# A change to a kernel

A Trainium2 kernel in Tile for eight cores. Each change is traced through the code before it is run; then its result is given, and at the end why.

## The inputs

From the reference program:

~~~python
kernel_name = 'mk_prb_d1_jaxref_r8_0222c1'
~~~

The reference program's inputs, by name, type and shape, before any split over the cores:

~~~text
L0_attn_q_input: bfloat16 [4, 512, 256]
L0_attn_Wq: bfloat16 [256, 256]
L0_attn_bq: bfloat16 [256]
L0_attn_Wk: bfloat16 [16, 256]
L0_attn_bk: bfloat16 [16]
L0_attn_Wv: bfloat16 [16, 256]
L0_attn_bv: bfloat16 [16]
L0_attn_Wo: bfloat16 [256, 256]
L0_attn_bo: bfloat16 [256]
L0_ffn_w_router: bfloat16 [256, 32]
L0_ffn_corr_bias: bfloat16 [32]
L0_ffn_gate_w: bfloat16 [32, 256, 176]
L0_ffn_up_w: bfloat16 [32, 256, 176]
L0_ffn_down_w: bfloat16 [32, 176, 256]
L0_ffn_sh_gate_w: bfloat16 [256, 352]
L0_ffn_sh_up_w: bfloat16 [256, 352]
L0_ffn_sh_down_w: bfloat16 [352, 256]
~~~

## The kernel

This version passes the check below.

~~~python
import concourse.bass as bass
import concourse.tile as tile
from concourse import mybir
from concourse.masks import make_identity
BF = mybir.dt.bfloat16
F32 = mybir.dt.float32
ALU = mybir.AluOpType
ACT = mybir.ActivationFunctionType
AX = mybir.AxisListType
T = 512
NT = 4
D = 256
E = 32
EL = 16
M = 176
NH = 8
JG = 11
JR = 2 * JG
JT = JR + 2
SAFE2 = 4900.0
ALL8 = [list(range(8))]
PE, DVE, ACTE, POOL, SP = (mybir.EngineType.PE, mybir.EngineType.DVE, mybir.EngineType.Activation, mybir.EngineType.Pool, mybir.EngineType.SP)
def input_shard_spec():
    b = ("core_a", "core_b")
    return {
        "L0_attn_q_input": (b, None, None),
        "L0_attn_Wq": ("hbm", None),
        "L0_attn_bq": ("hbm",),
        "L0_attn_Wo": (None, "hbm"),
        "L0_ffn_gate_w": ("hbm", None, None),
        "L0_ffn_up_w": ("hbm", None, None),
        "L0_ffn_down_w": ("hbm", None, None),
        "L0_ffn_sh_gate_w": (None, "hbm"),
        "L0_ffn_sh_up_w": (None, "hbm"),
        "L0_ffn_sh_down_w": ("hbm", None),
    }
def kernel(tc, ins, outs):
    nc = tc.nc
    out = outs[0]
    x_d = ins["L0_attn_q_input"]
    with (
        tc.sbuf_pool(name="const", bufs=1) as cp,
        tc.sbuf_pool(name="wts", bufs=1) as wp,
        tc.sbuf_pool(name="act", bufs=1) as ap,
        tc.sbuf_pool(name="small", bufs=1) as sp,
        tc.sbuf_pool(name="work", bufs=4) as kp,
        tc.manual_schedule(),
    ):
        ident = cp.tile([128, 128], BF, name="ident")
        make_identity(nc, ident[:])
        ones = cp.tile([128, 128], BF, name="ones")
        nc.vector.memset(ones[:], 1.0)
        bq_r = wp.tile([1, 2, 4, 32], BF, name="bq_r")
        bk_r = wp.tile([1, 4, 32], BF, name="bk_r")
        nc.vector.memset(bq_r[:], 0.0)
        nc.vector.memset(bk_r[:], 0.0)
        nc.vector.memset(bk_r[:, :, 16:17], 1.0)
        x_sb = ap.tile([128, NT, D], BF, name="x_sb")
        xr = x_d[0, :, :].rearrange("(n p) d -> p n d", p=128)
        wq_sb = wp.tile([128, D], BF, name="wq_sb")
        wkv_sb = wp.tile([32, D], BF, name="wkv_sb")
        wr = wp.tile([128, 2, E], BF, name="wr")
        gw = wp.tile([128, 2, EL, M], BF, name="gw")
        uw = wp.tile([128, 2, EL, M], BF, name="uw")
        dw = wp.tile([128, JT, D], BF, name="dw")
        cbias = wp.tile([128, E], BF, name="cbias")
        wo_sb = wp.tile([128, 2, 128], BF, name="wo_sb")
        bo_b = wp.tile([128, D], BF, name="bo_b")
        nc.sync.dma_start(out=x_sb[:, 0:2, :], in_=xr[:, 0:2, :])
        nc.scalar.dma_start(out=x_sb[:, 2:4, :], in_=xr[:, 2:4, :])
        nc.sync.dma_start(out=wq_sb[:], in_=ins["L0_attn_Wq"][:, :])
        nc.scalar.dma_start(out=wkv_sb[0:16, :], in_=ins["L0_attn_Wk"][:, :])
        nc.gpsimd.dma_start(out=wkv_sb[16:32, :], in_=ins["L0_attn_Wv"][:, :])
        nc.gpsimd.dma_start(out=bq_r[:, :, :, 0:16], in_=ins["L0_attn_bq"][:].rearrange("(o s j d) -> o (s j) d", o=1, s=2, j=4))
        nc.gpsimd.dma_start(out=bk_r[:, :, 0:16], in_=ins["L0_attn_bk"][:].unsqueeze(0).unsqueeze(0).broadcast_to([1, 4, 16]))
        nc.scalar.preload_act_table_set("natural_log_exp_and_others")
        sgw = wp.tile([128, 2, M], BF, name="sgw")
        suw = wp.tile([128, 2, M], BF, name="suw")
        bv_b = wp.tile([128, 17], BF, name="bv_b")
        def ffn_load(w, nm, g, k):
            nc.sync.dma_start(out=w[:, k, g * 8 : (g + 1) * 8, :],
                              in_=ins[nm][g * 8 : (g + 1) * 8, :, :].rearrange("e (p k) m -> k p e m", k=2)[k])
        nc.sync.dma_start(out=sgw[:], in_=ins["L0_ffn_sh_gate_w"][:, :].rearrange("(p k) m -> p k m", k=2))
        nc.sync.dma_start(out=suw[:], in_=ins["L0_ffn_sh_up_w"][:, :].rearrange("(p k) m -> p k m", k=2))
        ffn_load(gw, "L0_ffn_gate_w", 0, 0)
        nc.sync.dma_start(out=wr[:], in_=ins["L0_ffn_w_router"][:, :].rearrange("(p k) e -> p k e", k=2))
        nc.sync.dma_start(out=bv_b[:, 0:16], in_=ins["L0_attn_bv"][:].partition_broadcast(128))
        ffn_load(gw, "L0_ffn_gate_w", 0, 1)
        nc.sync.dma_start(out=cbias[:], in_=ins["L0_ffn_corr_bias"][:].partition_broadcast(128))
        ffn_load(uw, "L0_ffn_up_w", 0, 0)
        ffn_load(uw, "L0_ffn_up_w", 0, 1)
        nc.sync.dma_start(out=wo_sb[:], in_=ins["L0_attn_Wo"][:, :].rearrange("(n p) h -> p n h", p=128))
        nc.sync.dma_start(out=bo_b[:], in_=ins["L0_attn_bo"][:].partition_broadcast(128))
        for w, nm in ((gw, "L0_ffn_gate_w"), (uw, "L0_ffn_up_w")):
            for k in range(2):
                ffn_load(w, nm, 1, k)
        for g in range(2):
            nc.sync.dma_start(out=dw[:, g * JG : (g + 1) * JG, :],
                              in_=ins["L0_ffn_down_w"][g * 8 : (g + 1) * 8, :, :].rearrange("e m h -> (e m) h").rearrange("(p j) h -> p j h", j=JG))
        nc.sync.dma_start(out=dw[:, JR, :], in_=ins["L0_ffn_sh_down_w"][0:128, :])
        nc.gpsimd.memset(dw[:, JR + 1, :], 0.0)
        nc.sync.dma_start(out=dw[0:48, JR + 1, :], in_=ins["L0_ffn_sh_down_w"][128:176, :])
        wqT = wp.tile([128, 2, 2, 4, 32], BF, name="wqT")
        wkT = wp.tile([128, 2, 4, 32], BF, name="wkT")
        wvT = wp.tile([128, 2, 17], BF, name="wvT")
        eps = sp.tile([128, 1], F32, name="eps")
        nc.vector.memset(wqT[:], 0.0)
        nc.vector.memset(bv_b[:, 16:17], 1.0)
        nc.vector.memset(eps[:], 1e-5)
        nc.vector.memset(wkT[:], 0.0)
        nc.vector.memset(wvT[:], 0.0)
        kz = ap.tile([128, 4, T], BF, name="kz")
        kf = ap.tile([128, T], BF, name="kf")
        hsel = sp.tile([128, 4], BF, name="hsel")
        nc.gpsimd.memset(hsel[:], 0.0)
        for j in range(4):
            nc.gpsimd.memset(hsel[32 * j : 32 * j + 32, j : j + 1], 1.0)
        nmask = cp.tile([128, 128], F32, name="nmask")
        nc.gpsimd.memset(nmask[:], 0.0)
        nc.gpsimd.affine_select(out=nmask[:], in_=nmask[:], pattern=[[-1, 128]], base=0, channel_multiplier=1,
                                compare_op=ALU.is_gt, fill=-1e30)
        mpad = ap.tile([128, NT, 4, 32], BF, name="mpad")
        nc.gpsimd.memset(mpad[:], 0.0)
        shw = wp.tile([128, 2, 128], BF, name="shw")
        nc.gpsimd.memset(shw[:], 0.0)
        nc.gpsimd.tensor_copy(out=shw[:, :, 0:48], in_=sgw[:, :, 128:176])
        nc.gpsimd.tensor_copy(out=shw[:, :, 64:112], in_=suw[:, :, 128:176])
        pid = nc.gpsimd.partition_id()
        e_lo = (pid % 2) * EL
        stats = sp.tile([128, NT, 6], F32, name="stats")
        mv = sp.tile([128, NT, 2], F32, name="mv")
        rstd = sp.tile([128, NT], F32, name="rstd")
        xn = ap.tile([128, NT, D], BF, name="xn")
        xnT = ap.tile([128, 2, T], BF, name="xnT")
        xT = ap.tile([128, 2, T], BF, name="xT")
        qT = ap.tile([128, 2, T], BF, name="qT")
        sq = ap.tile([128, 3, T], BF, name="sq")
        v1 = ap.tile([128, NT, 17], BF, name="v1")
        woT = wp.tile([128, D], BF, name="woT")
        bcol = sp.tile([128, 3], F32, name="bcol")
        lgs = sp.tile([128, NT + 1, E], F32, name="lgs")
        flag = sp.tile([128, 1], mybir.dt.int32, name="flag")
        at = ap.tile([128, NT, 128], BF, name="at")
        hT = ap.tile([128, JT, T], BF, name="hT")
        nc.gpsimd.memset(hT[:, JR + 1, :], 0.0)
        cB = ap.tile([128, 2, T], BF, name="cB")
        mrow = sp.tile([128, NT, 4], F32, name="mrow")
        def square(eng, i, t):
            eng.tensor_tensor(out=sq[:, i, :], in0=t, in1=t, op=ALU.mult)
        with tc.psum_pool(name="ps_p", bufs=1) as pp:
            xn_ps = [pp.tile([128, 2, 2, 128], BF, name=f"xn_ps{m}", tag="ab"[m]) for m in range(2)]
            warm = pp.tile([128, T], F32, name="warm", tag="c")
            xt_ps = [pp.tile([128, 2, 2, 128], BF, name="xt_ps0", tag="d")]
            b_ps = pp.tile([128, 3], F32, name="b_ps", tag="e")
            q0 = [None, pp.tile([128, 256], F32, name="q0_ps1", tag="f")]
            xt_ps.append(pp.tile([128, 2, 2, 128], BF, name="xt_ps1", tag="g"))
            w_ps = pp.tile([128, 2, 256], BF, name="w_ps", tag="h")
            def warmup(n):
                for i in range(n):
                    nc.tensor.matmul(warm[:], lhsT=ones[:], rhs=ones[:].unsqueeze(1).broadcast_to([128, 4, 128]), start=True, stop=True)
            def xt(m):
                for n in (2 * m, 2 * m + 1):
                    for k in range(2):
                        nc.tensor.transpose(xt_ps[m][:, n % 2, k, :], x_sb[:, n, k::2], ident[:])
            def xtcopy(m):
                nc.vector.tensor_copy(
                    out=xT[:, :, m * 256 : (m + 1) * 256].rearrange("p k (n t) -> p n k t", n=2), in_=xt_ps[m][:])
            def rs(m):
                r2 = rstd[:, 2 * m : 2 * m + 2]
                nc.scalar.activation(out=r2, in_=mv[:, 2 * m : 2 * m + 2, 1], func=ACT.Ln, bias=eps[:])
                nc.scalar.activation(out=r2, in_=r2, func=ACT.Exp, scale=-0.5)
            def xnorm(m):
                for n in (2 * m, 2 * m + 1):
                    nc.vector.tensor_scalar(out=xn[:, n, :], in0=x_sb[:, n, :], scalar1=mv[:, n, 0:1], scalar2=rstd[:, n : n + 1],
                                            op0=ALU.subtract, op1=ALU.mult)
            def xnt(m):
                for n in (2 * m, 2 * m + 1):
                    for k in range(2):
                        nc.tensor.transpose(xn_ps[m][:, n % 2, k, :], xn[:, n, k::2], ident[:])
                nc.vector.tensor_copy(
                    out=xnT[:, :, m * 256 : (m + 1) * 256].rearrange("p k (n t) -> p n k t", n=2), in_=xn_ps[m][:])
            def kcopy(eng, m, t):
                o = kf[:, m * 256 : (m + 1) * 256]
                if eng is nc.scalar:
                    nc.scalar.activation(out=o, in_=t, func=ACT.Identity, bias=bcol[:, 2:3])
                else:
                    eng.tensor_scalar(out=o, in0=t, scalar1=bcol[:, 2:3], scalar2=None, op0=ALU.add)
            def qcopy(eng, s, lo, hi, t):
                if eng is nc.scalar:
                    nc.scalar.activation(out=qT[:, s, lo:hi], in_=t, func=ACT.Identity, scale=0.25, bias=bcol[:, s : s + 1])
                else:
                    eng.tensor_scalar(out=qT[:, s, lo:hi], in0=t, scalar1=0.25, scalar2=bcol[:, s : s + 1], op0=ALU.mult, op1=ALU.add)
            def proj(t, w, lo, hi):
                for k in range(2):
                    nc.tensor.matmul(t, lhsT=w[:, k].rearrange("p j d -> p (j d)"), rhs=xnT[:, k, lo:hi], start=(k == 0), stop=(k == 1))
            warmup(5)
            for m in range(2):
                for n in (2 * m, 2 * m + 1):
                    nc.vector.bn_stats(out=stats[:, n, :], in_=x_sb[:, n, :])
                for n in (2 * m, 2 * m + 1):
                    nc.vector.bn_aggr(out=mv[:, n, :], in_=stats[:, n, :])
            xt(0)
            rs(0)
            rs(1)
            warmup(1)
            for k in range(2):
                nc.tensor.transpose(w_ps[:, k, 0:128], wq_sb[:, k::2], ident[:])
                nc.tensor.transpose(w_ps[:, k, 128:160], wkv_sb[:, k::2], ident[0:32, 0:32])
            xt(1)
            xnorm(0)
            nc.vector.tensor_copy(out=wkT[:, :, :, 0:16], in_=w_ps[:, :, 128:144].unsqueeze(2).broadcast_to([128, 2, 4, 16]))
            nc.scalar.copy(out=wqT[:, :, :, :, 0:16].rearrange("p k s j d -> p k (s j) d"),
                           in_=w_ps[:, :, 0:128].rearrange("p k (a d) -> p k a d", d=16))
            nc.scalar.preload_act_table_set("exp_and_others")
            xnorm(1)
            warmup(1)
            xnt(0)
            for s in range(2):
                nc.tensor.matmul(b_ps[:, s : s + 1], lhsT=bq_r[:, s, :, :].rearrange("o j d -> o (j d)"), rhs=ones[0:1, 0:1], start=True, stop=True)
            nc.tensor.matmul(b_ps[:, 2:3], lhsT=bk_r[:].rearrange("o j d -> o (j d)"), rhs=ones[0:1, 0:1], start=True, stop=True)
            nc.vector.tensor_scalar(out=bcol[:, 0:2], in0=b_ps[:, 0:2], scalar1=0.25, scalar2=None, op0=ALU.mult)
            nc.vector.tensor_copy(out=bcol[:, 2:3], in_=b_ps[:, 2:3])
            xnt(1)
            k0_ps = pp.tile([128, 256], F32, name="k0_ps", tag="a")
            k1_ps = pp.tile([128, 256], F32, name="k1_ps", tag="c")
            q0[0] = pp.tile([128, 256], F32, name="q0_ps0", tag="e")
            proj(k0_ps[:], wkT, 0, 256)
            proj(q0[0][:], wqT[:, :, 0], 0, 256)
            proj(k1_ps[:], wkT, 256, T)
            proj(q0[1][:], wqT[:, :, 0], 256, T)
            qcopy(nc.scalar, 0, 0, 256, q0[0][:])
            qcopy(nc.scalar, 0, 256, T, q0[1][:])
            kcopy(nc.vector, 0, k0_ps[:])
            kcopy(nc.vector, 1, k1_ps[:])
            nc.vector.tensor_copy(out=wvT[:, :, 0:16], in_=w_ps[:, :, 144:160])
            xtcopy(0)
            xtcopy(1)
            square(nc.gpsimd, 0, qT[:, 0, :])
        with (
            tc.psum_pool(name="ps_st", bufs=2, reuse_waits="tile") as pst,
            tc.psum_pool(name="ps_f", bufs=3, reuse_waits="tile") as pf,
            tc.psum_pool(name="ps_o", bufs=1, reuse_waits="tile") as po,
        ):
            def ab(s, pair):
                return [[(hh, c, s, 2 * pair + hh, sb) for c, sb in cb for hh in range(2)] for cb in (((0, 0),), ((0, 1), (384, 3)))]
            UNITS = []
            for pair in range(2):
                UNITS += ab(0, pair)
                UNITS.append([(hh, s * 256, s, 2 * pair + hh, 2) for s in range(2) for hh in range(2)])
            UNITS += [ab(1, pair)[i] for i in range(2) for pair in range(2)]
            PV_AT = {5: (0, 0), 7: (0, 1), 10: (1, 0), 11: (1, 1)}
            REDO = ab(0, 0) + ab(0, 1) + [[(j // 2, j % 2 * 256, 0, j, 2) for j in range(4)]]
            REDO_PV_AT = {6: (0, 0), 7: (0, 1)}
            qTf = qT[:].rearrange("p s t -> p (s t)")
            q1 = pf.tile([128, T], F32, name="q1_ps", tag="f")
            def logits():
                t = po.tile([128, T], F32, name="lg_ps", tag="o")
                lg = t[:, 0 : (NT + 1) * E].rearrange("p (n e) -> p n e", e=E)
                v_ps = t[:, 192 : 192 + NT * 17].rearrange("p (n d) -> p n d", d=17)
                for n in range(NT):
                    for k in range(2):
                        nc.tensor.matmul(v_ps[:, n, :], lhsT=xnT[:, k, n * 128 : (n + 1) * 128], rhs=wvT[:, k, :], start=(k == 0), stop=(k == 1))
                for k in range(2):
                    nc.tensor.matmul(lg[:, NT, :], lhsT=ones[:], rhs=wr[:, k, :], start=(k == 0), stop=(k == 1))
                for n in range(NT):
                    for k in range(2):
                        nc.tensor.matmul(lg[:, n, :], lhsT=xT[:, k, n * 128 : (n + 1) * 128], rhs=wr[:, k, :], start=(k == 0), stop=(k == 1))
                nc.vector.tensor_tensor(out=v1[:], in0=v_ps, in1=bv_b[:].unsqueeze(1).broadcast_to([128, NT, 17]), op=ALU.add)
                nc.vector.tensor_copy(out=lgs[:], in_=lg)
                square(nc.vector, 1, qT[:, 1, :])
                square(nc.vector, 2, kf[:])
            def first():
                p = newp(UNITS[0])
                for lo, hi in ((0, 256), (256, T)):
                    st = pst.tile([128, 2, T], F32, name="st", tag="st")
                    for hh in range(2):
                        r = slice(32 * hh, 32 * hh + 32)
                        nc.tensor.matmul(st[:, hh, lo:hi], lhsT=kf[r, 0:128], rhs=qT[r, 0, lo:hi], start=True, stop=True, skip_group_check=True)
                    nc.scalar.activation(out=p[:, :, lo:hi], in_=st[:, :, lo:hi], func=ACT.Exp)
                    if lo == 0:
                        proj(q1[:], wqT[:, :, 1], 0, T)
                        qcopy(nc.vector, 1, 0, T, q1[:])
                mask(UNITS[0], p)
            pu = {}
            def scores(unit, reg):
                if reg is None:
                    whole = pst.tile([128, 2, T], F32, name="st", tag="st")
                    st = [whole[:, hh, :] for hh in range(2)]
                else:
                    st = [pf.tile([128, T], F32, name=f"s{hh}_ps", tag="f")[:] for hh in range(2)]
                for hh, c, s, j, sb in unit:
                    w = T - 128 * sb
                    if reg is None:
                        r = slice(32 * j, 32 * j + 32)
                        nc.tensor.matmul(st[hh][:, c : c + w], lhsT=kf[r, sb * 128 : (sb + 1) * 128], rhs=qT[r, s, sb * 128 :],
                                         start=True, stop=True, skip_group_check=True)
                    else:
                        nc.tensor.matmul(st[hh][:, c : c + w], lhsT=kz[:, j, sb * 128 : (sb + 1) * 128],
                                         rhs=qTf[:, bass.ds(reg * T + sb * 128, w)], start=True, stop=True, skip_group_check=True)
                return (whole[:], st) if reg is None else (None, st)
            def newp(unit):
                p = kp.tile([128, 2, T], BF, name="p", tag="p", bufs=8)
                for hh, c, s, j, sb in unit:
                    pu[s, j, sb] = p[:, hh, c : c + T - 128 * sb]
                return p
            def mask(unit, p):
                p = p[:].rearrange("p h (a t) -> p h a t", a=4)
                cs = sorted({c // 128 for _, c, _, _, _ in unit})
                for a in (slice(0, 4, 2),) if cs == [0, 2] else cs:
                    d = p[:, :, a, :]
                    nc.gpsimd.affine_select(out=d, in_=d, pattern=[[0, 2], [0, 2], [1, 128]] if cs == [0, 2] else [[0, 2], [1, 128]], base=0,
                                            channel_multiplier=-1, compare_op=ALU.is_gt, fill=0.0)
            def pv(s, j, o):
                for n in range(NT):
                    for sb in range(n + 1):
                        nc.tensor.matmul(o[:, j, n, :], lhsT=pu[s, j, sb][:, (n - sb) * 128 : (n - sb + 1) * 128], rhs=v1[:, sb, :],
                                         start=(sb == 0), stop=(sb == n))
            def norm(s, o):
                den = kp.tile([128, 4, NT, 1], F32, name="den")
                nc.vector.tensor_scalar(out=den[:], in0=o[:, :, :, 16:17], scalar1=1e-37, scalar2=None, op0=ALU.max)
                nc.vector.reciprocal(out=den[:], in_=den[:])
                nc.vector.tensor_tensor(out=at[:, :, bass.ds(s * 64, 64)].rearrange("p n (h d) -> p h n d", d=16), in0=o[:, :, :, 0:16],
                                        in1=den[:].broadcast_to([128, 4, NT, 16]), op=ALU.mult)
            def row_max(s):
                for n in range(NT):
                    w = (n + 1) * 128
                    nh = min(4, T // w)
                    for j in range(0, 4, nh):
                        t = po.tile([128, T], F32, name="s_ps", tag="o")
                        tv = t[:, 0 : nh * w].rearrange("p (j s) -> p j s", j=nh)
                        nc.tensor.matmul(tv, lhsT=qTf[:, bass.ds(s * T + n * 128, 128)], rhs=kz[:, j : j + nh, 0:w], start=True, stop=True)
                        nc.vector.tensor_tensor(out=tv[:, :, w - 128 : w], in0=tv[:, :, w - 128 : w],
                                                in1=nmask[:].unsqueeze(1).broadcast_to([128, nh, 128]), op=ALU.add)
                        nc.vector.tensor_reduce(out=mrow[:, n, j : j + nh], in_=tv, axis=AX.X, op=ALU.max, negate=True)
                    if n == 0:
                        nc.vector.memset(mrow[0:1, 0, :], 0.0)
                    nc.vector.tensor_copy(out=mpad[:, n, :, 16:17], in_=mrow[:, n, :].unsqueeze(2))
                t = po.tile([128, T], BF, name="mt_ps", tag="o")
                for n in range(NT):
                    nc.tensor.transpose(t[:, n * 128 : (n + 1) * 128], mpad[:, n, :, :].rearrange("p j d -> p (j d)"), ident[:])
                qs = qTf[:, bass.ds(s * T, T)]
                nc.vector.tensor_tensor(out=qs, in0=qs, in1=t[:], op=ALU.add)
            b2 = sp.tile([128, 128], BF, name="b2")
            nc.gpsimd.memset(b2[:], 0.0)
            def bound():
                qn = po.tile([128, NT, 3, 4], F32, name="qn_ps", tag="o")
                for n in range(NT):
                    for s in (0, 1):
                        nc.tensor.matmul(qn[:, n, s, :], lhsT=sq[:, s, n * 128 : (n + 1) * 128], rhs=hsel[:], start=True, stop=True)
                    nc.tensor.matmul(qn[:, n, 2, 0:1], lhsT=sq[:, 2, n * 128 : (n + 1) * 128], rhs=hsel[:, 0:1], start=True, stop=True)
                yield
                nc.vector.tensor_reduce(out=b2[:, 0:1], in_=qn[:, :, 0:2, :], axis=AX.XYZ, op=ALU.max)
                nc.vector.tensor_reduce(out=b2[:, 32:33], in_=qn[:, :, 2, 0:1], axis=AX.XY, op=ALU.max)
                yield
                br = po.tile([128, 128], F32, name="br_ps", tag="o")
                nc.tensor.matmul(br[:], lhsT=b2[:], rhs=ident[:], start=True, stop=True)
                yield
                b1 = sp.tile([128, 2], F32, name="b1")
                nc.vector.tensor_reduce(out=b1[0:33, 0:1], in_=br[0:33, :], axis=AX.X, op=ALU.max)
                nc.vector.tensor_tensor(out=b1[0:1, 1:2], in0=b1[0:1, 0:1], in1=b1[32:33, 0:1], op=ALU.mult)
                nc.vector.tensor_scalar(out=flag[0:1, :], in0=b1[0:1, 1:2], scalar1=SAFE2, scalar2=None, op0=ALU.is_le)
                yield
            r1 = sp.tile([128, NT, E], F32, name="r1")
            msk = sp.tile([128, NT, E], F32, name="msk")
            sc = sp.tile([128, NT, E], F32, name="sc")
            sfc = sp.tile([128, NT, E], F32, name="sfc")
            cmb = sp.tile([128, NT, EL], BF, name="cmb")
            def router():
                nc.gpsimd.tensor_tensor(out=r1[:], in0=lgs[:, NT, :].unsqueeze(1).broadcast_to([128, NT, E]),
                                                in1=mv[:, :, 0:1].broadcast_to([128, NT, E]), op=ALU.mult)
                nc.gpsimd.tensor_tensor(out=r1[:], in0=lgs[:, 0:NT, :], in1=r1[:], op=ALU.subtract)
                nc.gpsimd.tensor_tensor(out=r1[:], in0=r1[:], in1=rstd[:].unsqueeze(2).broadcast_to([128, NT, E]), op=ALU.mult)
                yield
                nc.scalar.activation(out=sc[:], in_=r1[:], func=ACT.Tanh, scale=0.5)
                yield
                nc.gpsimd.tensor_scalar(out=sc[:], in0=sc[:], scalar1=0.5, scalar2=0.5, op0=ALU.mult, op1=ALU.add)
                nc.gpsimd.tensor_tensor(out=sfc[:], in0=sc[:], in1=cbias[:].unsqueeze(1).broadcast_to([128, NT, E]), op=ALU.add)
                yield
                v4 = sfc[:].rearrange("p n (g a b) -> p (n g) a b", a=2, b=2)
                mx = sp.tile([128, NT * 8, 2], F32, name="mx")
                mn = sp.tile([128, NT * 8, 2], F32, name="mn")
                gs = sp.tile([128, NT * 8], F32, name="gs")
                nc.vector.tensor_tensor(out=mx[:], in0=v4[:, :, :, 0], in1=v4[:, :, :, 1], op=ALU.max)
                nc.vector.tensor_tensor(out=mn[:], in0=v4[:, :, :, 0], in1=v4[:, :, :, 1], op=ALU.min)
                nc.vector.tensor_tensor(out=mn[:], in0=mx[:], in1=mn[:], op=ALU.add)
                nc.vector.tensor_tensor(out=gs[:], in0=mx[:, :, 0], in1=mx[:, :, 1], op=ALU.add)
                nc.vector.tensor_tensor(out=mn[:, :, 0], in0=mn[:, :, 0], in1=mn[:, :, 1], op=ALU.max)
                nc.vector.tensor_tensor(out=gs[:], in0=gs[:], in1=mn[:, :, 0], op=ALU.max)
                yield
                t8 = sp.tile([128, NT, 8], F32, name="t8")
                for n in range(NT):
                    nc.vector.max(out=t8[:, n, :], in_=gs[:, n * 8 : (n + 1) * 8])
                pen = sp.tile([128, NT, 8], F32, name="pen")
                gs3 = gs[:].rearrange("p (n g) -> p n g", g=8)
                nc.vector.tensor_tensor(out=pen[:], in0=gs3, in1=t8[:, :, 3:4].broadcast_to([128, NT, 8]), op=ALU.is_lt)
                yield
                nc.vector.scalar_tensor_tensor(
                    out=msk[:].rearrange("p n (g a) -> p (n g) a", a=4),
                    in0=pen[:].rearrange("p n g -> p (n g)").unsqueeze(2).broadcast_to([128, NT * 8, 4]), scalar=-1e30,
                    in1=sfc[:].rearrange("p n (g a) -> p (n g) a", a=4), op0=ALU.mult, op1=ALU.add)
                t8b = sp.tile([128, NT, 8], F32, name="t8b")
                for n in range(NT):
                    nc.vector.max(out=t8b[:, n, :], in_=msk[:, n, :])
                nc.vector.tensor_tensor(out=msk[:], in0=msk[:], in1=t8b[:, :, 5:6].broadcast_to([128, NT, E]), op=ALU.is_ge)
                yield
            def cols(w, jt, k):
                if jt < JR:
                    g, j = divmod(jt, JG)
                    return w[:, k, g * 8 : (g + 1) * 8, :].rearrange("p e m -> p (e m)")[:, j::JG]
                return (sgw if w is gw else suw)[:, k, 0:128]
            def gate_up(jt, wide=False):
                if wide:
                    st = pst.tile([128, 2, T], F32, name="st", tag="st")
                g = st[:, 0, :] if wide else pf.tile([128, T], F32, name="g_ps", tag="f")[:]
                if jt == JT - 1:
                    for k in range(2):
                        nc.tensor.matmul(g, lhsT=shw[:, k, :], rhs=xnT[:, k, :], start=(k == 0), stop=(k == 1))
                    yield g[0:48, :]
                    yield g[0:48, :], g[64:112, :]
                    return
                for k in range(2):
                    nc.tensor.matmul(g, lhsT=cols(gw, jt, k), rhs=xnT[:, k, :], start=(k == 0), stop=(k == 1))
                yield g
                u = st[:, 1, :] if wide else pf.tile([128, T], F32, name="u_ps", tag="f")[:]
                for k in range(2):
                    nc.tensor.matmul(u, lhsT=cols(uw, jt, k), rhs=xnT[:, k, :], start=(k == 0), stop=(k == 1))
                yield g, u
            def early_tanh(jt, g):
                r = 128 if jt < JT - 1 else 48
                e = kp.tile([128, T], F32, name="eg", tag="eg", bufs=2)
                nc.scalar.activation(out=e[0:r, :], in_=g, func=ACT.Tanh, scale=0.5)
                return e[0:r, :]
            def early_half(jt, e, g):
                nc.vector.scalar_tensor_tensor(out=e, in0=e, scalar=1.0, in1=g, op0=ALU.add, op1=ALU.mult)
            def early_mul(jt, e, u):
                r = 128 if jt < JT - 1 else 48
                nc.vector.scalar_tensor_tensor(out=hT[0:r, jt, :], in0=e, scalar=0.5, in1=u, op0=ALU.mult, op1=ALU.mult)
            def attend(units, pv_at, fill=None, reg=None):
                for u in range(len(units) + 3):
                    if u == 0 and reg is None:
                        first()
                    elif u < len(units):
                        whole, st = scores(units[u], reg)
                        p = newp(units[u])
                        if reg is None:
                            nc.scalar.activation(out=p[:], in_=whole, func=ACT.Exp)
                        else:
                            for hh in range(2):
                                nc.scalar.activation(out=p[:, hh, :], in_=st[hh], func=ACT.Exp)
                        mask(units[u], p)
                    if u in pv_at:
                        s, pair = pv_at[u]
                        if pair == 0:
                            o = po.tile([128, 4, NT, 17], F32, name="o_ps", tag="o")
                        for hh in range(2):
                            pv(s, 2 * pair + hh, o)
                        if pair == 1:
                            norm(s if reg is None else reg, o)
                    if fill:
                        fill(u)
            gens, th, rt, bd = {}, {}, router(), bound()
            def gate(jt, *between):
                gens[jt] = gate_up(jt)
                g = next(gens[jt])
                for step in between:
                    next(step)
                th[jt] = early_tanh(jt, g)
                early_half(jt, th[jt], g)
            def up(jt, *between):
                u = next(gens[jt])[1]
                for step in between:
                    next(step)
                early_mul(jt, th[jt], u)
            ahead = {}
            def rows_gate(jt):
                ahead[jt] = gate_up(jt, wide=jt % 3 != 2)
                next(ahead[jt])
            def rows_up(jt):
                ahead[jt] = next(ahead[jt])
            def rows_pe(jt):
                rows_gate(jt)
                rows_up(jt)
            def rows_post(jt):
                g, u = ahead.pop(jt)
                sg = kp.tile([128, T], BF, name="sg")
                nc.scalar.activation(out=sg[:], in_=g, func=ACT.Silu)
                nc.vector.tensor_tensor(out=hT[:, jt, :], in0=u, in1=sg[:], op=ALU.mult)
            STEPS = {
                1: (logits, lambda: gate(JR), lambda: next(rt)),
                2: (lambda: up(JR, bd, bd),),
                3: (lambda: gate(JR + 1, bd, bd), lambda: up(JR + 1)),
                4: (lambda: next(rt), lambda: next(rt), lambda: gate(0)),
                5: (lambda: up(0), lambda: next(rt)),
                6: (lambda: gate(1),),
                7: (lambda: up(1), lambda: next(rt), lambda: rows_gate(2), lambda: next(rt)),
                9: (lambda: rows_up(2), lambda: rows_pe(3), lambda: nc.scalar.preload_act_table_set("silu_and_others")),
                11: (lambda: rows_post(2),),
            }
            def fill(u):
                for step in STEPS.get(u, ()):
                    step()
            attend(UNITS, PV_AT, fill)
            rows_pe(4)
            safe = nc.values_load(flag[0:1, 0:1], engines=(PE, DVE, ACTE, POOL, SP), min_val=0, max_val=1)
            with tc.If(safe < 1, preferred_fallthrough_block=True):
                nc.vector.memset(kz[:], 0.0)
                for j in range(4):
                    r = slice(32 * j, 32 * j + 32)
                    nc.vector.tensor_copy(out=kz[r, j, :], in_=kf[r, :])
                with tc.For_i(0, 2) as s:
                    row_max(s)
                    attend(REDO, REDO_PV_AT, reg=s)
                nc.scalar.preload_act_table_set("silu_and_others")
            xb = ap.tile([128, NT, D], F32, name="xb")
            cx = sp.tile([128, NT, EL, 16], BF, name="cx")
            nc.gpsimd.tensor_tensor(out=cmb[:], in0=msk[:, :, bass.ds(e_lo, EL)], in1=sc[:, :, bass.ds(e_lo, EL)], op=ALU.mult)
            nc.gpsimd.tensor_copy(out=cx[:], in_=cmb[:].unsqueeze(3).broadcast_to([128, NT, EL, 16]))
            for n in range(NT):
                nc.gpsimd.tensor_tensor(out=xb[:, n, :], in0=x_sb[:, n, :], in1=bo_b[:], op=ALU.add)
            atT = ap.tile([128, NT, 128], BF, name="atT")
            fin = ap.tile([128, NT, 4, D], BF, name="fin")
            out_r = out[:, :, :].rearrange("b (n p) d -> n p b d", p=128)
            def weigh(j0, j1, n):
                ts = slice(n * 128, (n + 1) * 128)
                nc.vector.tensor_tensor(out=hT[:, j0:j1, ts], in0=hT[:, j0:j1, ts],
                                        in1=cB[:, j0 // JG, ts].unsqueeze(1).broadcast_to([128, j1 - j0, 128]), op=ALU.mult)
            WEIGH = {15: (0, 6), 16: (6, JG), 18: (JG, 17), 20: (17, 19), 21: (19, 22)}
            for jt in range(3, JR):
                if jt not in ahead:
                    rows_pe(jt)
                rows_post(jt)
                if jt == 5:
                    t = po.tile([128, D], BF, name="tpo", tag="o")
                    for k in range(2):
                        nc.tensor.transpose(t[:, k * 128 : (k + 1) * 128], wo_sb[:, k, :], ident[:])
                    nc.scalar.copy(out=woT[:], in_=t[:])
                if jt in (9, 10):
                    t = po.tile([128, T], BF, name="cb_ps", tag="o")
                    for n in range(NT):
                        nc.tensor.transpose(t[:, n * 128 : (n + 1) * 128],
                                            cx[:, n, (jt - 9) * 8 : (jt - 8) * 8, :].rearrange("p e r -> p (e r)"), ident[:])
                    nc.scalar.copy(out=cB[:, jt - 9, :], in_=t[:])
                if jt == 6:
                    t = po.tile([128, T], BF, name="at_ps", tag="o")
                    for n in range(NT):
                        nc.tensor.transpose(t[:, n * 128 : (n + 1) * 128], at[:, n, :], ident[:])
                    nc.scalar.copy(out=atT[:].rearrange("p n t -> p (n t)"), in_=t[:])
                if jt in WEIGH:
                    weigh(*WEIGH[jt], 0)
            CH = ((0, 0, D), (1, 0, D), (2, 0, D), (3, 0, 144), (3, 144, 64), (3, 208, 48))
            every = [ap.tile([128, 8, w], BF, name=f"every{i}") for i, (_, _, w) in enumerate(CH)]
            with tc.collective(replica_groups=ALL8, shared_outs=[e[:] for e in every], sems=len(CH)) as cc:
                def finish(i):
                    n, c, w = CH[i]
                    cc.wait_inc(cc.sems[i], 16, acquire=[every[i][:]])
                    ev = every[i][:].rearrange("p (b two) d -> p b two d", two=2)
                    for h, q in ((1, nc.scalar), (0, nc.sync)):
                        b = slice(2 * h, 2 * h + 2)
                        nc.vector.tensor_tensor(out=fin[:, n, b, c : c + w], in0=ev[:, b, 0, :], in1=ev[:, b, 1, :], op=ALU.add)
                        if c + w == D:
                            q.dma_start(out=out_r[n][:, b, :], in_=fin[:, n, b, :])
                for i, (n, c, w) in enumerate(CH):
                    ts = slice(n * 128, (n + 1) * 128)
                    cs = slice(c, c + w)
                    y = pf.tile([128, w], F32, name="y_ps", tag="f")
                    nc.tensor.matmul(y[:], lhsT=atT[:, n, :], rhs=woT[:, cs], start=True, stop=False)
                    for m, jt in enumerate((JR, JR + 1, *range(JR))):
                        nc.tensor.matmul(y[:], lhsT=hT[:, jt, ts], rhs=dw[:, jt, cs], start=False, stop=(m == JT - 1))
                    if i < 2:
                        for m in ((1,), (2, 3))[i]:
                            weigh(0, JG, m)
                            weigh(JG, JR, m)
                    po_sb = ap.tile([128, w], BF, name=f"po_sb{i}")
                    nc.vector.scalar_tensor_tensor(out=po_sb[:], in0=xb[:, n, cs], scalar=0.5, in1=y[:], op0=ALU.mult, op1=ALU.add)
                    cc.remote_dma_broadcast_einops(every[i][:], po_sb[:], remote_sem=cc.sems[i], repeat="R p f -> S p R f")
                    if i in (1, 3):
                        finish(i // 2)
                for i in range(2, len(CH)):
                    finish(i)
~~~

## The check

Each version is built for the chip and then run in the instruction-level simulator with its race detector on. The run must end, and the outputs must be finite and agree with the reference within bounds. A version can fail by a data race, a semaphore race, a deadlock, NaN or inf, wrong values, a read of memory that it has not written, or a refusal by the build. The simulator fills memory that was never written with NaN and refuses most reads of bytes that still belong to an earlier tile. Tile gives a tile its slot at its first write; tiles of one tag take their slots in the order in which the code first writes them, while other ready work may be reordered; a deadlock over slots is found when the kernel is built.

## Change 1, to the kernel above

~~~diff
--- before.py
+++ after.py
@@ -409,9 +409,9 @@
                     return w[:, k, g * 8 : (g + 1) * 8, :].rearrange("p e m -> p (e m)")[:, j::JG]
                 return (sgw if w is gw else suw)[:, k, 0:128]
             def gate_up(jt, wide=False):
-                if wide:
+                if wide and jt != 3:
                     st = pst.tile([128, 2, T], F32, name="st", tag="st")
-                g = st[:, 0, :] if wide else pf.tile([128, T], F32, name="g_ps", tag="f")[:]
+                g = st[:, 0, :] if wide and jt != 3 else pf.tile([128, T], F32, name="g_ps", tag="f")[:]
                 if jt == JT - 1:
                     for k in range(2):
                         nc.tensor.matmul(g, lhsT=shw[:, k, :], rhs=xnT[:, k, :], start=(k == 0), stop=(k == 1))
@@ -421,6 +421,8 @@
                 for k in range(2):
                     nc.tensor.matmul(g, lhsT=cols(gw, jt, k), rhs=xnT[:, k, :], start=(k == 0), stop=(k == 1))
                 yield g
+                if jt == 3:
+                    st = pst.tile([128, 2, T], F32, name="st", tag="st")
                 u = st[:, 1, :] if wide else pf.tile([128, T], F32, name="u_ps", tag="f")[:]
                 for k in range(2):
                     nc.tensor.matmul(u, lhsT=cols(uw, jt, k), rhs=xnT[:, k, :], start=(k == 0), stop=(k == 1))
@@ -493,7 +495,7 @@
                 5: (lambda: up(0), lambda: next(rt)),
                 6: (lambda: gate(1),),
                 7: (lambda: up(1), lambda: next(rt), lambda: rows_gate(2), lambda: next(rt)),
-                9: (lambda: rows_up(2), lambda: rows_pe(3), lambda: nc.scalar.preload_act_table_set("silu_and_others")),
+                9: (lambda: rows_up(2), lambda: rows_gate(3), lambda: rows_up(3), lambda: nc.scalar.preload_act_table_set("silu_and_others")),
                 11: (lambda: rows_post(2),),
             }
             def fill(u):
~~~

### Trace

1. The hunks in order.
   - `gate_up` start: for jt 3 the `st` tile (pool ps_st, tag "st") is no longer made first, and `g` becomes a `pf` tile (tag "f", 3 slots of one bank).
   - After `yield g`: for jt 3 a `pst` tile is made, and `u = st[:, 1, :]` uses it.
   - STEPS[9]: `rows_pe(3)` becomes `rows_gate(3)` then `rows_up(3)`.

2. Hunk 3: `rows_pe` is `rows_gate(jt)` then `rows_up(jt)`, so the third hunk issues the same calls in the same order. Closed.

3. Are names and shapes right in the generator? jt 3 reaches `gate_up` only through `rows_gate`, with `wide=jt % 3 != 2`, which is True. The first two lines then skip `st` and give `g` as [128, 512] F32. After the first yield `st` is bound before `u = st[:, 1, :]` reads it. The generator yields `g` and then `g, u`; `rows_up` stores the pair and `rows_post(3)` pops it. The other jt keep their old path. No unbound name.

4. Is an unwritten half read? In jt 3's new `st`, half 0 is never written. Its only reader is `nc.vector.tensor_tensor(out=hT[:, jt, :], in0=u, ...)`, which reads half 1. That half is filled whole by two matmuls, the first with `start=(k == 0)`. `g` is filled likewise in its own bank. Silu reads `g` and the DVE multiply has one PSUM input, both legal. The bank count stays 2x2 + 3 + 1 = 8.

5. Can the "f" slots be met at u = 9? First writes under the tag are q1; g, u of JR; g of JR+1; g, u of 0; g, u of 1; g, u of 2; now g of 3. At u = 9, g2 and u2 are live until `rows_post(2)` at u = 11. Tile g3 takes the third slot, once g1 and u1 are finished by `early_half`/`early_mul` from u = 6 and 7. Those DVE instructions precede and wait only on earlier work: `up(1)` is issued before `rows_gate(2)`. No cycle.

6. The "st" order: `scores(units[9], None)` takes a slot, then u3, then `rows_pe(4)`. UNITS has 3 + 3 + 4 = 10 entries, so no later score takes a slot. u3 waits for the exp of unit 8 and tile 4 for the exp of unit 9, both already traced. The next "st" is jt 6, after `rows_post(3)`. Half 0 of the reused slot is also safe: the old exp is waited for by u3 on PE, and jt 6's matmuls follow on PE.

7. The conditional block is the sharper place. Previously jt 3 and 4 held both "st" slots across `tc.If`, and "f" was empty, since jt 2 was posted at u = 11. Now g3 holds one of three "f" slots until `rows_post(3)` after the block. In the block, `scores` with `reg` takes two "f" tiles per unit. Are two free slots enough?
   Unit 0 writes s0 and s1 in the two free slots. Its two exps are issued directly after and read them whole, which frees both. Unit 1's s0 waits on the first exp and s1 on the second. The five REDO units per trip continue so, and the second trip starts with the same two free. PE waits on ACT, and ACT waits only on earlier PE work or on slots of "p" (8 buffers, 5 units per trip). No cycle.

8. Would a fixed rotation break step 7? Numbering from q1 = 0, g3 is tile 10 (slot 1), s0 and s1 are 11 and 12, and unit 1's s0 is 13, which would be slot 1 again, held until after the block: a deadlock. Tile, however, takes slots from a pool of free ones rather than by index, so tile 13 takes a slot freed by unit 0's exps. This closes step 7, resting on that allocator behaviour; the printed lines do not show it.

9. Does g3 survive the block? REDO writes only its own "f" tiles, and a live tile's slot is not given out. Tiles jt 3 and 4 in "st" already crossed the block in the same manner, with Silu after it. After the block, jt 5 is the next "f" user and `rows_post(3)` comes first, at jt = 3.

10. Bank collisions: g3 and u3 are in separate banks, each with its own has_written region under `start=True`. The Trainium skill's PSUM page says a `first_mm` clears the whole bank it writes, and neither bank holds another group. Values are the same sums.

11. Forecast: the change moves one gate output to another PSUM bank with the same values. The riskiest access is REDO's two "f" tiles beside the live g3. It closes on `nc.scalar.activation(out=p[:, hh, :], in_=st[hh], func=ACT.Exp)`, which frees both slots before the next unit. A deadlock found by the build is the remaining alternative. A pass is expected.

Verdict before the run: it passes the check (chance of passing: 73 in 100).

### Result

The version deadlocked.

~~~text
concourse.bass_interp.DeadlockException: Deadlock detected!
Tile s0_ps_704 (needed by I-631, BassTileConditionalBlock from kernel.py::507) is waiting for a slot of tag 'f' of pool 'ps_f' (bufs=3); only 1 of that tag's slots is held (by g_ps_557), but this control-flow block can't start until as many are free as its body uses.
If the tiles on a line above must be live at the same time, raise bufs= for their tag or give some of them another tag.
Core 0, ins I-800, InstTensorTensor from kernel.py::518 deadlocked waiting for instruction I-631, BassTileConditionalBlock from kernel.py::507 to start in instruction I-800
Core 0, ins I-801, InstTensorCopy from kernel.py::519 deadlocked waiting for instruction I-800, InstTensorTensor from kernel.py::518 to complete in instruction I-801
Core 0, ins I-802, InstTensorTensor from kernel.py::521 deadlocked waiting for instruction I-801, InstTensorCopy from kernel.py::519 to start in instruction I-802
Core 0, ins I-803, InstTensorTensor from kernel.py::521 deadlocked waiting for instruction I-802, InstTensorTensor from kernel.py::521 to start in instruction I-803
Core 0, ins I-804, InstTensorTensor from kernel.py::521 deadlocked waiting for instruction I-803, InstTensorTensor from kernel.py::521 to start in instruction I-804
Core 0, ins I-809, InstActivation from kernel.py::488 deadlocked waiting for instruction I-631, BassTileConditionalBlock from kernel.py::507 to start in instruction I-809
Core 0, ins I-810, InstTensorTensor from kernel.py::489 deadlocked waiting for instruction I-809, InstActivation from kernel.py::488 to complete in instruction I-810
Core 0, ins I-810, InstTensorTensor from kernel.py::489 deadlocked waiting for instruction I-631, BassTileConditionalBlock from kernel.py::507 to start in instruction I-810
Core 0, ins I-812, InstActivation from kernels/tile_own_b4f33211a3
~~~

## Trying a fix

The message says that the block at line 507, I-631, cannot start: of the 3 slots of tag 'f', g_ps_557 holds one, and the body needs more than the two left. Its five REDO units make ten "f" tiles per trip, so it likely counts all 3. Step 7 allocated slots inside a running block; the block needs them before it starts. The changed `g =` line puts jt 3's gate output in "f"; its reader, `rows_post(3)`, follows the block, which fits I-809 (line 488) waiting for I-631. The message is cut after I-812. A repair can end g3's use before `tc.If`. All 8 banks are taken, so `bufs` cannot rise; posting jt 3 after jt 2 at u = 11 frees "f". The later loop must then start at 4, or `jt not in ahead` would recompute jt 3.

~~~diff
--- before.py
+++ after.py
@@ -497,5 +497,5 @@
                 7: (lambda: up(1), lambda: next(rt), lambda: rows_gate(2), lambda: next(rt)),
                 9: (lambda: rows_up(2), lambda: rows_gate(3), lambda: rows_up(3), lambda: nc.scalar.preload_act_table_set("silu_and_others")),
-                11: (lambda: rows_post(2),),
+                11: (lambda: rows_post(2), lambda: rows_post(3)),
             }
             def fill(u):
@@ -528,5 +528,5 @@
                                         in1=cB[:, j0 // JG, ts].unsqueeze(1).broadcast_to([128, j1 - j0, 128]), op=ALU.mult)
             WEIGH = {15: (0, 6), 16: (6, JG), 18: (JG, 17), 20: (17, 19), 21: (19, 22)}
-            for jt in range(3, JR):
+            for jt in range(4, JR):
                 if jt not in ahead:
                     rows_pe(jt)
~~~

With g3 and u3 read before the block, all three "f" slots are free when it starts; tile 4 stays in "st", a tag the body does not use. Silu of jt 3 follows the table preload of u = 9, and no Exp comes between. The block does not write hT, and the loop has no step keyed to jt 3. A remaining risk is another held slot that the cut message hides; the count shows none. Chance of passing: 93 in 100.

The patched version passed the check.

The run confirms that with `rows_post(3)` at u = 11 the block finds its slots and the values hold; it was not run on a chip. The patch cures the fault for the check and keeps every line of change 1. It gives up holding jt 3's Silu and multiply until after the block. The two edits were tested only together. jt 4 still crosses in "st", so no other place needs mending.

## Why change 1 failed

The deciding rule comes from the message: a control-flow block cannot start until as many slots of a tag are free as its body uses for tiles first written in it. The wait is circular when the holder's last reader stands after the block and, as under `tc.manual_schedule()` here, has to wait for the block to start. Before change 1 nothing held "f" there: jt 2 was posted at u = 11, and jt 3 and jt 4 lay in "st", which the body never uses.

On a chip. The build stops while the instructions are being ordered, so no program exists and nothing reaches a chip.

The trace in hindsight. Step 7 reached the right place, "Are two free slots enough?", and closed it wrongly. It ran the units one by one, as if slots were handed out inside a block already started, and never asked what the block needs before it starts. Setting the body's ten "f" tiles against `bufs=3`, beside a tile read only by the later `rows_post(3)`, would have raised that question. Step 11 repeats the same false closure.

Step 8 met a deadlock and dismissed it on an allocator behaviour that it admitted the code did not show. Its fixed rotation was not the rule either, since the message counts free slots.

Step 9 leaned on the "st" tiles having crossed the block. That proves nothing for "f": the REDO path uses no "st" tile. The "f" count in step 5 and the "st" order in step 6 recount correctly up to the block.

To carry over. When a change leaves a tile live across a conditional block, compare the slots still free in its tag with all the slots that the block's body uses for tiles first written in it, not with what one iteration needs; by the message, the block starts only when that many are free.
